# A change to a kernel

A Trainium2 kernel in raw Bass. Each change is traced through the code before it is run; then its result is given, and at the end why.

## The inputs

The reference program's inputs, by name, type and shape:

~~~text
x: float32 [4, 256, 256]
itok_BxS_13_99985: int32 [4, 256]
ctx_2048: float32 [4, 256, 256]
L0_attn_Wq: float32 [256, 256]
L0_attn_Wk: float32 [256, 256]
L0_attn_Wv: float32 [256, 256]
L0_attn_Wo: float32 [256, 256]
L0_attn_Wg1: float32 [256, 16]
L0_attn_Wg2: float32 [16, 256]
L0_attn_norm_weight: float32 [256]
L0_ffn_conv_w: float32 [256, 2]
L0_ffn_Wq: float32 [256, 128]
L0_ffn_Wk: float32 [256, 128]
L0_ffn_Wv: float32 [256, 256]
L0_ffn_Wg: float32 [256, 256]
L0_ffn_router_w: float32 [16, 16, 2]
L0_ffn_Wout: float32 [256, 256]
~~~

## The kernel

This version passes the check below. Parts that the changes do not touch are left out, as marked.

~~~python
from contextlib import ExitStack
import numpy as np
import concourse.bass as bass
from concourse import mybir
ALU = mybir.AluOpType
ACT = mybir.ActivationFunctionType
AX = mybir.AxisListType
F32 = mybir.dt.float32
I32 = mybir.dt.int32
P = 128
B, S, D = 4, 256, 256
TILES = B * S // P
KT = D // P
H, HD = 16, 16
HK = 8
L = B
E = 4
VOCAB = 12500
PER_EXPERT = VOCAB // E
LN_EPS, RMS_EPS = 1e-5, 1e-6
C_IDENT = 0
C_CAUSAL = C_IDENT + P
C_ROPE = C_CAUSAL + P
# ... lines 24 to 30 stand in the diff
C_END = C_SLOT + P
SLOTS = 7
ITEMS = [(0, 2), (2, 4), (4, 6), (6, 7)]
GROUPS = [(0, 0, 2), (0, 2, 4), (1, 0, 2), (1, 2, 3), (1, 3, 4)]
LATE = len(GROUPS) - 2
def shape_constants():
    c = np.zeros((P, C_END), np.float32)
    p = np.arange(P)
# ... lines 39 to 47 stand in the diff
        ang = (positions.astype(np.float32)[:, None] * theta[None, :]).astype(np.float64)
        cos, sin = np.cos(ang), np.sin(ang)
        return np.stack([np.concatenate([cos, cos], -1), np.concatenate([-sin, sin], -1)], 1)
    for half in range(2):
        c[:, C_ROPE + half * 2 * HD:C_ROPE + (half + 1) * 2 * HD] = rope(p + P * half, HD).reshape(P, -1)
# ... lines 53 to 61 left out
def decoder_block(nc, x, tokens, ctx, wq, wk, wv, wo, wg1, wg2, norm_w, conv_w, fwq, fwk, fwv, fwg, router, fwout,
                  consts, out):
    stack = ExitStack()
    with stack:
        def sb(name, shape, dt=F32):
            return stack.enter_context(nc.sbuf_tensor(name, shape, dt))
        bank = [stack.enter_context(nc.psum_tensor(f"bank{i}", [P, 512], F32)) for i in range(8)]
        made = {}
        def S_(name):
            if name not in made:
                made[name] = stack.enter_context(nc.semaphore(name))
            return made[name]
        con = sb("con", [P, C_END])
        x_sb = sb("x_sb", [P, TILES, D])
# ... lines 76 to 84 stand in the diff
        ctxT = sb("ctxT", [P, E, KT, D])
        slot_w = sb("slot_w", [P, SLOTS, KT, D])
# ... lines 87 to 97 left out
        before = sb("before", [P, 2, E - 1, SLOTS])
# ... lines 99 to 106 left out
        gate = sb("gate", [P, TILES, D])
        qk = sb("qk", [P, 2, 2 * D])
        rcos = sb("rcos", [P, 2, 2 * D])
        rsin = sb("rsin", [P, 2, 2 * D])
# ... lines 111 to 117 stand in the diff
        og = sb("og", [P, 4, D])
# ... lines 119 to 130 left out
        xs = sb("xs", [P, SLOTS, D])
        xsT = sb("xsT", [P, 2, KT, 2, P])
        zsil = rcos
        aT = rsin[:, :, :].rearrange("p b (s f n) -> p b s f n", s=2, f=KT)
        ys = qkr
        yg = sb("yg", [P, L, D])
# ... lines 137 to 143 stand in the diff
        ys_d = [nc.dram_tensor(f"ys_d{c}", (SLOTS * P, D), F32) for c in range(2)]
# ... lines 145 to 147 left out
        after = qx[:, :, :, :, :].rearrange("p b k h n -> p (b k h n)")
# ... lines 149 to 178 left out
        ident = con[:, C_IDENT:C_IDENT + P]
        causal = con[:, C_CAUSAL:C_CAUSAL + P]
        rope_c = con[:, C_ROPE:C_ROPE + 4 * HD].rearrange("p (f c d) -> p f c d", f=2, c=2)
        decay = con[:, C_DECAY:C_DECAY + 2 * H].rearrange("p (c h) -> p c h", c=2)
        rope2 = con[:, C_ROPE2:C_ROPE2 + L * 2 * HK].rearrange("p (l c d) -> p l c d", l=L, c=2)
# ... lines 184 to 189 stand in the diff
            return ap.rearrange("p (h e) -> p h e", e=e)
        def two(ap):
# ... lines 192 to 197 stand in the diff
            return 7 if j >= L and j % 2 else 2
# ... lines 199 to 206 left out
        def _(eng):
            eng.dma_start(con[:, :], consts).then_inc(S_("consts_in"), 16)
            for g in range(TILES // 2):
                if g == 1:
                    eng.dma_start(w_v[:, :, :], rows(wv)).then_inc(S_("wv_in"), 16)
# ... lines 212 to 214 left out
            eng.dma_start(w_o[:, :, :], rows(wo)).then_inc(S_("wo_in"), 16)
            eng.dma_start(ctx_sb[:, :, :, :], ctx.rearrange("e (k p) d -> p e k d", p=P)).then_inc(S_("ctx_in"), 16)
            eng.dma_start(f_w1[:, :, 0:128], rows(fwq)).then_inc(S_("f_in"), 16)
            eng.dma_start(f_w1[:, :, 384:512], rows(fwk)).then_inc(S_("f_in"), 16)
            eng.dma_start(f_w1[:, :, 128:384], rows(fwv)).then_inc(S_("f_in"), 16)
            eng.dma_start(f_w2[:, :, 0:D], rows(fwg)).then_inc(S_("f_in"), 16)
            eng.dma_start(f_out[:, :, :], rows(fwout)).then_inc(S_("f_in"), 16)
            eng.dma_start(cw[:, :, :], rows(conv_w)).then_inc(S_("f_in"), 16)
            eng.dma_start(rt[:, :, :, :].rearrange("p h e r -> p (h e r)"),
                          router.rearrange("h e r -> (h e r)").partition_broadcast(P)).then_inc(S_("f_in"), 16)
# ... lines 225 to 267 stand in the diff
                    for qk_ in range(2):
                        eng.tensor_tensor(
                            heads(rope_tab[:, half, cs, qk_ * D:(qk_ + 1) * D]),
                            rope_c[:, half, cs, :].unsqueeze(1).to_broadcast([P, H, HD]),
                            decay[:, qk_, :].unsqueeze(2).to_broadcast([P, H, HD]),
                            ALU.mult).then_inc(S_("rope_tab"), 1)
            def sine_part(i):
                eng.wait_ge(S_("rope_tab"), 4 * (i // L + 1))
                if i >= 2:
                    eng.wait_ge(S_("roped"), i - 1)
# ... lines 278 to 320 left out
            def ln_scale(n, i):
                ln_rstd(n, i)
                eng.wait_ge(S_(f"ln{n}_rstd"), 2 * i + 2)
                eng.tensor_scalar(shift[:, n, i:i + 1], agg[:, n, i, 0:1], rstd[:, n, i:i + 1], -1.0,
                                  ALU.mult, ALU.mult).then_inc(S_(f"ln{n}_shift"), 1)
# ... lines 326 to 490 left out
            root_of_last(3)
# ... lines 492 to 501 stand in the diff
               .then_inc(S_("tok_in"), 16)
            def silu_qk(i):
                eng.wait_ge(S_("qk_made"), i + 1)
                if i >= 2:
                    eng.wait_ge(S_("roped"), i - 1)
                eng.activation(qk[:, i % 2, :], bank[0][:, :], ACT.Silu).then_inc(S_("qk_silu"), 1)
            def copy_v(i):
# ... lines 509 to 511 left out
                if i >= 3:
                    eng.wait_ge(S_("o_made"), 4 * (i - 2))
                    eng.wait_ge(S_("state_made"), min(i - 2, L))
                eng.activation(v_sb[:, i % 3, :, 0:HD], heads(bank[1][:, 0:D]), ACT.Copy).then_inc(S_("v_copied"), 1)
            def expand_q(i):
                eng.wait_ge(S_("qkT_made"), i + 1)
                if i >= 2:
                    eng.wait_ge(S_("scores_made"), 4 * (i - 1))
                    eng.wait_ge(S_("o_made"), 4 * (i - 1))
# ... lines 521 to 531 stand in the diff
                    eng.wait_ge(S_("o_ms"), i - 1)
                eng.activation(osq[:, i % 2, :], og[:, i % 4, :], ACT.Square).then_inc(S_("o_squared"), 1)
            def scale1(i):
                eng.wait_ge(S_("ln0_shift"), i + 1)
                eng.activation(h1[:, i, :], x1[:, i % 2, :], ACT.Identity, bias=shift[:, 0, i:i + 1],
                               scale=rstd[:, 0, i:i + 1]).then_inc(S_("h1_done"), 1)
# ... lines 538 to 541 left out
            def copy_ctxT(n):
                eng.wait_ge(S_("ctxT_made"), n + 1)
                eng.activation(ctxT[:, n, :, :], bank[3 + n % 2][:, :].rearrange("p (k d) -> p k d", k=KT), ACT.Copy)\
                   .then_inc(S_("ctxT_copied"), 1)
            def copy_oT(i):
# ... lines 547 to 549 left out
                eng.activation(oT[:, i % 2, :], bank[5][:, :], ACT.Copy).then_inc(S_("oT_copied"), 1)
            def copy_onT(i):
                eng.wait_ge(S_("onT_made"), i + 1)
# ... lines 553 to 561 stand in the diff
                if i == 0:
                    for n in range(E):
                        copy_ctxT(n)
                if i + 1 < TILES:
# ... lines 566 to 576 left out
            def copy_xsT(n):
                s0, s1 = ITEMS[n % len(ITEMS)]
                eng.wait_ge(S_("xsT_made"), n + 1)
                if n >= 2:
                    eng.wait_ge(S_("z_made"), n - 1)
                eng.activation(xsT[:, n % 2, :, 0:s1 - s0, :],
                               bank[7][:, :].rearrange("p (k s n) -> p k s n", k=KT, s=2)[:, :, 0:s1 - s0, :], ACT.Copy)\
                   .then_inc(S_("xsT_copied"), 1)
            def silu_z(n):
                s0, s1 = ITEMS[n % len(ITEMS)]
# ... lines 587 to 592 stand in the diff
                s0, s1 = ITEMS[n % len(ITEMS)]
# ... lines 594 to 600 stand in the diff
                              ys[:, n % 2, 0:(s1 - s0) * D].rearrange("p (s d) -> p s d", d=D))\
                   .then_inc(S_(f"ys_stored{n % len(ITEMS)}"), 16)
# ... lines 603 to 612 left out
            def copy_step(j):
                l, c = j % L, j // L
                eng.wait_ge(S_("f2_made"), j + 1)
                eng.activation(fd[:, c, l, :], bank[5][:, D:D + H], ACT.Copy).then_inc(S_("d_copied"), 1)
# ... lines 617 to 625 left out
                eng.activation(fv[:, c, l, :], bank[6][:, P:3 * P], ACT.Copy).then_inc(S_("fv_copied"), 1)
# ... lines 627 to 649 left out
            def step_in(j):
                silu_conv(j)
                if j % L < L - 1:
# ... lines 653 to 673 stand in the diff
            copy_ctxT(0)
# ... lines 675 to 716 left out
            scale1(3)
            copy_oT(6)
            square_o(6)
            copy_onT(4)
            copy_oT(7)
            copy_xsT(0)
            square_o(7)
            copy_onT(5)
            scale1(4)
            copy_xsT(1)
            silu_z(0)
            copy_xsT(2)
            copy_onT(6)
            scale1(5)
            copy_xsT(3)
            silu_z(1)
            copy_ys(0)
            copy_onT(7)
            scale1(6)
            silu_z(2)
            copy_ys(1)
            copy_ys(2)
            scale1(7)
            silu_z(3)
            copy_ys(3)
            copy_xsT(4)
            silu_z(4)
            scale2(0)
            copy_xsT(5)
# ... lines 746 to 799 left out
            finish(6)
# ... lines 801 to 815 stand in the diff
                ins.then_inc(S_("dve_chain"), 1)
                eng.wait_ge(S_("dve_chain"), chain[0])
            def mark_experts():
# ... lines 819 to 826 left out
                eng.tensor_copy(onehot[:, :, :, E - 1], ge[:, :, :, E - 2]).then_inc(S_("onehot"), 1)
            def place_tokens():
# ... lines 829 to 848 left out
                eng.tensor_copy(slot_e[:, :, :], slot_f[:, :, :]).then_inc(S_("slots_known"), 1)
            def inverse_root(dst, src, n, scale, eps, done):
# ... lines 851 to 853 left out
                for step in range(3):
                    link(eng.scalar_tensor_tensor(out=a, in0=v, scalar=-0.5, in1=dst, op0=ALU.mult, op1=ALU.mult))
                    link(eng.tensor_tensor(a, a, dst, ALU.mult))
                    last = eng.scalar_tensor_tensor(out=dst, in0=a, scalar=1.5, in1=dst, op0=ALU.add, op1=ALU.mult)
                    if step < 2:
                        link(last)
                last.then_inc(S_(done), 1)
# ... lines 861 to 865 left out
            def rope_add(i):
                eng.wait_ge(S_("cosine"), i + 1)
                eng.wait_ge(S_("sine"), 2 * i + 2)
                if i >= 2:
                    eng.wait_ge(S_("qkT_made"), i - 1)
                    eng.wait_ge(S_("kT_made"), i - 1)
                    eng.wait_ge(S_("state_made"), min(i - 1, L))
                eng.tensor_tensor(qkr[:, i % 2, :], rcos[:, i % 2, :], rsin[:, i % 2, :], ALU.add)\
                   .then_inc(S_("roped"), 1)
            def mask_scores(i, g):
                eng.wait_ge(S_("scores_made"), 4 * i + g + 1)
                if i >= 2:
                    eng.wait_ge(S_("o_made"), 4 * (i - 1))
                eng.tensor_tensor(probs[:, i % 2, 4 * g:4 * g + 4, :],
                                  bank[3 + g % 2][:, :].rearrange("p (h n) -> p h n", h=4),
# ... lines 881 to 896 stand in the diff
                eng.wait_ge(S_("o_squared"), i + 1)
                if i >= 4 and i % 2 == 0:
                    eng.wait_ge(S_("o_rstd"), i // 2 - 1)
                eng.tensor_reduce(oms[:, i // 2 % 2, i % 2, :], heads(osq[:, i % 2, :]), AX.X, ALU.add)\
# ... lines 901 to 912 left out
            def residual1(i):
                eng.wait_ge(S_("wo_made"), i + 1)
                if i >= 2:
                    eng.wait_ge(S_("h1_done"), i - 1)
                eng.tensor_tensor(x1[:, i % 2, :], bank[6][:, D:2 * D], x_sb[:, i, :], ALU.add)\
                   .then_inc(S_("ln0_sum"), 1)
                ln_stats(0, i, x1[:, i % 2, :])
# ... lines 920 to 927 left out
            def centre_values(k):
                eng.wait_ge(S_("wd"), KT)
                link(eng.tensor_reduce(wv_sum[:, k, :], heads(f_w1[:, k, 128:384]), AX.X, ALU.add))
                eng.scalar_tensor_tensor(out=heads(f_w1[:, k, 128:384]),
                                         in0=wv_sum[:, k, :].unsqueeze(2).to_broadcast([P, H, HD]),
                                         scalar=-1.0 / HD, in1=heads(f_w1[:, k, 128:384]),
                                         op0=ALU.mult, op1=ALU.add).then_inc(S_("wv_centred"), 1)
# ... lines 935 to 958 left out
            def activate(n):
                s0, s1 = ITEMS[n % len(ITEMS)]
# ... lines 961 to 1002 left out
            def pair_weights(g):
# ... lines 1004 to 1013 left out
                eng.tensor_tensor(wg, sm, coef[:, 0:n * H].rearrange("p (l h) -> p l h", l=n).unsqueeze(2)
                                  .to_broadcast([P, n, l1, H]), ALU.mult).then_inc(S_("weights"), 1)
            def weigh_pairs(g):
# ... lines 1017 to 1021 left out
                for l in range(l0, l1):
                    a, b = pair(l), pair(l + 1)
                    eng.tensor_tensor(amat[:, a * H:b * H].rearrange("p (m h) -> p m h", h=H),
                                      dots[:, a * H:b * H].rearrange("p (m h) -> p m h", h=H),
                                      wg[:, l - l0, 0:l + 1, :], ALU.mult).then_inc(S_("amat"), 1)
# ... lines 1027 to 1069 left out
            def residual3(g):
                c, l0, l1 = GROUPS[g]
                eng.wait_ge(S_("fout_made"), L * c + l1)
                for l in range(l0, l1):
                    j = L * c + l
                    if j >= 4:
                        eng.wait_ge(S_("out_done"), j - 3)
                    eng.tensor_tensor(x3[:, j % 4, :], bank[4][:, (l - l0) * D:(l - l0 + 1) * D], h2[:, j, :],
# ... lines 1078 to 1087 stand in the diff
            copy_xT(4)
            copy_xT(5)
# ... lines 1090 to 1168 left out
            residual1(4)
            gate_o(7)
            sum_o(7)
            root_o(3)
            residual1(5)
            activate(0)
            residual1(6)
            activate(1)
            activate(2)
            residual1(7)
            activate(3)
            residual2(0)
            residual2(1)
            activate(4)
# ... lines 1183 to 1239 left out
        def _(eng):
            def transpose2(dst, src):
                for k in range(KT):
                    last = eng.transpose(dst[:, k * P:(k + 1) * P], src[:, k * P:(k + 1) * P], ident)
                return last
            def project(dst, lhsT, w):
# ... lines 1246 to 1257 stand in the diff
                eng.wait_ge(S_(f"x_in{t // 2}"), 16)
# ... lines 1259 to 1271 stand in the diff
                else:
                    eng.wait_ge(S_("qk_silu"), i)
                eng.wait_ge(S_("xT_copied"), max(i, 1) + 1)
                project(bank[0][:, :], xT[:, :, i * P:(i + 1) * P], w_qk[:, :, :]).then_inc(S_("qk_made"), 1)
            def proj_v(i):
# ... lines 1277 to 1280 left out
                if i >= 3:
# ... lines 1282 to 1306 stand in the diff
            def scores(i, f):
                eng.wait_ge(S_("q_expanded"), 4 * i + 4)
                eng.wait_ge(S_("kT_copied"), i + 1)
                for half in range(2):
                    done = 4 * i + 2 * f + half
                    if done >= 2:
# ... lines 1313 to 1320 stand in the diff
                if g == 0:
# ... lines 1322 to 1338 stand in the diff
                                      probs[:, i % 2, h, :], start=(i < L), stop=True)
                last.then_inc(S_("o_made"), 1)
            def make_state(i):
# ... lines 1342 to 1349 stand in the diff
                eng.wait_ge(S_("oT_copied"), i + 1)
                eng.wait_ge(S_("v_copied"), min(i + 3, TILES))
                if i:
                    eng.wait_ge(S_("gated"), i)
                for g in range(4):
                    last = eng.transpose(bank[1][:, g * P:(g + 1) * P], oT[:, i % 2, g * P:(g + 1) * P], ident)
                last.then_inc(S_("o_back"), 1)
# ... lines 1357 to 1364 stand in the diff
                    for r in range(KT):
                        last = eng.transpose(bank[3 + n % 2][:, k * D + r * P:k * D + (r + 1) * P],
                                             ctx_sb[:, n, r, k * P:(k + 1) * P], ident)
                last.then_inc(S_("ctxT_made"), 1)
            def rank_tokens():
# ... lines 1370 to 1373 left out
                eng.wait_ge(S_("xT_copied"), TILES)
# ... lines 1375 to 1377 left out
                for b in range(B):
                    last = eng.matmul(bank[6][:, n:n + m], ones[:, :], flat[:, b * m:(b + 1) * m],
                                      start=(b == 0), stop=(b == B - 1))
                last.then_inc(S_("ranked"), 1)
# ... lines 1382 to 1404 left out
            def transpose_on(i):
                eng.wait_ge(S_("o_normed"), i + 1)
                if i:
                    eng.wait_ge(S_("ln0_sum"), i)
                else:
                    eng.wait_ge(S_("pos"), 1)
                transpose2(bank[6], on[:, i % 2, :]).then_inc(S_("onT_made"), 1)
            def project_o(i):
                if i == 0:
                    eng.wait_ge(S_("wo_scaled"), 2)
                eng.wait_ge(S_("onT_copied"), i + 1)
                project(bank[6][:, D:2 * D], onT[:, i % 2, :, :], w_o[:, :, :]).then_inc(S_("wo_made"), 1)
            def turn_slots(n):
                c, m = n // len(ITEMS), n % len(ITEMS)
                s0, s1 = ITEMS[m]
                eng.wait_ge(S_(f"xs_in{m}"), 16 * (c + 1))
                if n:
                    eng.wait_ge(S_("xsT_copied"), n)
                else:
                    eng.wait_ge(S_("kT_copied"), TILES)
                for q in range(s0, s1):
                    for k in range(KT):
                        a = (2 * k + q - s0) * P
                        last = eng.transpose(bank[7][:, a:a + P], xs[:, q, k * P:(k + 1) * P], ident)
                last.then_inc(S_("xsT_made"), 1)
            def slots_up(n):
# ... lines 1431 to 1438 stand in the diff
                    eng.wait_ge(S_(f"slot_w{q}"), 16 * (c + 1))
                    for f in range(KT):
                        a = (2 * (q - s0) + f) * P
                        for k in range(KT):
                            last = eng.matmul(bank[0][:, a:a + P], slot_w[:, q, k, f * P:(f + 1) * P],
                                              xsT[:, n % 2, k, q - s0, :], start=(k == 0), stop=(k == KT - 1))
                last.then_inc(S_("z_made"), 1)
            def slots_down(n):
# ... lines 1447 to 1459 stand in the diff
                eng.wait_ge(S_("h2_done"), j + 1)
                if j == 0:
                    eng.wait_ge(S_("q_expanded"), 4 * TILES)
                elif j <= L:
# ... lines 1464 to 1466 left out
                else:
                    eng.wait_ge(S_("conv"), 2 * (j - 1))
                    eng.wait_ge(S_("prev"), prev_of(j - 1))
                    if j == L + 1:
                        eng.wait_ge(S_("xsT_copied"), 2 * len(ITEMS))
                transpose2(bank[h2_bank(j)], h2[:, j, :]).then_inc(S_("h2T_made"), 1)
            def project_step(j):
# ... lines 1474 to 1477 left out
                else:
                    eng.wait_ge(S_("turned"), 4 * KT * 3)
                    eng.wait_ge(S_("wd"), 2)
                    eng.wait_ge(S_("oT_copied"), TILES)
                n = D + H + (P if l < 3 else 0)
                project(bank[5][:, 0:n], uT[:, j % 2, :, :], f_w2[:, :, 0:n]).then_inc(S_("f2_made"), 1)
                if j:
                    eng.wait_ge(S_("fv_copied"), j)
                else:
                    eng.wait_ge(S_("wv_centred"), 2)
                    eng.wait_ge(S_("ln0_sum"), TILES)
                project(bank[6][:, :], uT[:, j % 2, :, :], f_w1[:, :, :]).then_inc(S_("f1_made"), 1)
                if l < 2:
# ... lines 1491 to 1493 left out
                    elif j == L:
                        eng.wait_ge(S_("activated"), 2 * len(ITEMS))
# ... lines 1496 to 1499 left out
            def transpose_f(g):
# ... lines 1501 to 1504 left out
                else:
                    eng.wait_ge(S_("gated"), TILES)
# ... lines 1507 to 1509 left out
            def project_out(g):
# ... lines 1511 to 1513 left out
                    eng.wait_ge(S_("ln2_sum"), L * c + l0)
# ... lines 1515 to 1550 stand in the diff
            turn_q(2)
# ... lines 1552 to 1638 left out
            attend(7, 2)
            attend(7, 3)
            project_o(4)
            turn_back(7)
            turn_slots(0)
            transpose_on(5)
            turn_slots(1)
            slots_up(0)
            project_o(5)
            turn_slots(2)
            turn_slots(3)
            transpose_on(6)
            slots_up(1)
            project_o(6)
            slots_down(0)
            transpose_on(7)
            slots_up(2)
            slots_down(1)
            project_o(7)
            slots_down(2)
            slots_up(3)
            slots_down(3)
            turn_slots(4)
            slots_up(4)
            turn_slots(5)
            transpose_h2(0)
            slots_down(4)
# ... lines 1666 to 1701 left out
def kernel(**inputs):
# ... lines 1703 to 1708 left out
    for name in _INS:
        a = _np.ascontiguousarray(inputs[name])
        arrays[f"in_{name}"] = a
        args.append(nc.dram_tensor(f"in_{name}", a.shape, _mybir.dt.from_np(a.dtype), kind="ExternalInput").ap())
    c = shape_constants()
    arrays["shape_constants"] = c
    args.append(nc.dram_tensor("shape_constants", c.shape, _mybir.dt.float32, kind="ExternalInput").ap())
    args.append(nc.dram_tensor("out", (B, S, D), _mybir.dt.float32, kind="ExternalOutput").ap())
# ... lines 1717 to 1719 left out
~~~

## The check

Each version is built for the chip and then run in the instruction-level simulator with its race detector on. The run must end, and the outputs must be finite and agree with the reference within bounds. A version can fail by a data race, a semaphore race, a deadlock, NaN or inf, wrong values, a read of memory that it has not written, or a refusal by the build. The simulator fills memory that was never written with NaN and refuses most reads of bytes that still belong to an earlier tile.

## Change 1, to the kernel above

~~~diff
--- before.py
+++ after.py
@@ -24,7 +24,7 @@
 C_DECAY = C_ROPE + 2 * 2 * HD
 C_HEAD = C_DECAY + 2 * H
 C_CHUNK = C_HEAD + 4
-C_ROPE2 = C_CHUNK + 2 * KT
+C_ROPE2 = C_CHUNK + H
 C_TRIL = C_ROPE2 + L * 2 * HK
 C_POW = C_TRIL + L * L * H
 C_SLOT = C_POW + 1
@@ -39,9 +39,8 @@
     c[:, C_IDENT:C_IDENT + P] = np.eye(P)
     c[:, C_CAUSAL:C_CAUSAL + P] = p[None, :] >= p[:, None]
     slope = 2.0 ** (-8.0 * (np.arange(H) + 1.0) / H)
-    for f in range(KT):
-        for half in range(2):
-            c[:, C_CHUNK + 2 * f + half] = np.exp(-slope * P)[f * (H // KT) + p // HD] * (p // 64 == half)
+    for h in range(H):
+        c[:, C_CHUNK + h] = np.exp(-slope * P)[h] * (p // HD == h % (H // KT))
     def rope(positions, dim):
         half = dim // 2
         theta = (np.float32(10000.0) ** (-2.0 * np.arange(half, dtype=np.float32) / np.float32(dim))).astype(np.float32)
@@ -76,9 +75,9 @@
         xT = sb("xT", [P, KT, B * S])
         w_qk = sb("w_qk", [P, KT, 2 * D])
         w_v = sb("w_v", [P, KT, D])
-        w_g1 = sb("w_g1", [P, KT, HD])
-        w_g2 = sb("w_g2", [HD, D])
-        w_g = sb("w_g", [P, KT, D])
+        w_g1 = sb("w_g1", [P, KT, 32])
+        w_g2 = sb("w_g2", [64, D])
+        xg = sb("xg", [64, 2, 2, P])
         w_o = sb("w_o", [P, KT, D])
         nw = sb("nw", [P, KT])
         ctx_sb = sb("ctx_sb", [P, E, KT, D])
@@ -111,7 +110,8 @@
         qkr = sb("qkr", [P, 2, 2 * D])
         v_sb = sb("v_sb", [P, 3, H, 32])
         qx = sb("qx", [P, 2, KT, 4, P])
-        kT = sb("kT", [P, 2, KT, P])
+        qp = sb("qp", [P, 2, KT, P])
+        kT = sb("kT", [P, 3, KT, P])
         probs = sb("probs", [P, 2, H, P])
         state = sb("state", [P, B, KT, D])
         oT = sb("oT", [P, 2, 512])
@@ -137,7 +137,6 @@
         spare = yg[:, :, :].rearrange("p l n -> p (l n)")
         rt = spare[:, 0:512].rearrange("p (h e r) -> p h e r", h=H, r=2)
         wk_sin = spare[:, 512:768].rearrange("p (k n) -> p k n", k=KT)
-        w_g1T = spare[0:HD, 768:1024]
         rdiff = sb("rdiff", [P, D])
         wv_sum = sb("wv_sum", [P, KT, H])
         xs_d = [nc.dram_tensor(f"xs_d{c}", (SLOTS * P, D), F32) for c in range(2)]
@@ -184,6 +183,7 @@
         tril = con[:, C_TRIL:C_TRIL + L * L * H].rearrange("p (l m h) -> p l m h", l=L, m=L)
         half_neg = con[:, C_POW:C_POW + 1]
         count = con[:, C_SLOT:C_SLOT + P]
+        chunk = con[:, C_CHUNK:C_CHUNK + H]
         def rows(w):
             return w.rearrange("(k p) n -> p k n", p=P)
         def heads(ap, e=HD):
@@ -192,6 +192,8 @@
             return ap.rearrange("p (k n) -> p k n", k=KT)
         def x_bank(t):
             return t if t < 2 else 6 + t % 2
+        def y_bank(n):
+            return 3 if n >= len(ITEMS) else 0
         def pool_pairs(l):
             return (l + 1) // 2
         def h2_bank(j):
@@ -225,43 +227,62 @@
             eng.wait_ge(S_("zeros"), 2)
             for c in range(2):
                 eng.dma_start(xs_d[c][:, :].rearrange("(s q) d -> q s d", q=P), xs[:, :, :]).then_inc(S_("xs_zeroed"), 16)
+            chosen = []
             def expert_of(c, s):
                 return eng.value_load(slot_e[0:1, c, s:s + 1], min_val=0, max_val=E - 1)
             def fetch_expert(s, e):
                 eng.dma_start(slot_w[:, s, :, :], ctxT[:, bass.ds(e, 1), :, :].rearrange("p o k n -> p (o k) n"))\
                    .then_inc(S_(f"slot_w{s}"), 16)
-            def load_slots(c, m):
-                s0, s1 = ITEMS[m]
-                eng.wait_ge(S_(f"scattered{c}"), 16 * L)
-                if c:
-                    eng.wait_ge(S_("xsT_made"), m + 1)
-                eng.dma_start(xs[:, s0:s1, :], xs_d[c][s0 * P:s1 * P, :].rearrange("(s q) d -> q s d", q=P))\
-                   .then_inc(S_(f"xs_in{m}"), 16)
-            eng.wait_ge(S_("slots_known"), 1)
-            eng.wait_ge(S_("ctxT_copied"), E)
-            for s in range(SLOTS):
+            def fetch_first(s):
+                if s == 0:
+                    eng.wait_ge(S_("slots_known"), 1)
+                    eng.wait_ge(S_("ctxT_copied"), E)
                 fetch_expert(s, expert_of(0, s))
-            for m in range(len(ITEMS)):
-                load_slots(0, m)
-            chosen = [expert_of(1, s) for s in range(SLOTS)]
-            for m in range(len(ITEMS)):
-                if m == len(ITEMS) - 1:
-                    for k in range(len(ITEMS)):
-                        load_slots(1, k)
+            def choose_second():
+                eng.wait_ge(S_("slots_known"), 1)
+                for s in range(SLOTS):
+                    chosen.append(expert_of(1, s))
+            def fetch_second(m):
                 eng.wait_ge(S_("y_made"), m + 1)
                 for s in range(*ITEMS[m]):
                     fetch_expert(s, chosen[s])
-            for j in range(TILES):
+            def load_first(m):
+                s0, s1 = ITEMS[m]
+                eng.wait_ge(S_("scattered0"), 16 * L)
+                eng.dma_start(xs[:, s0:s1, :], xs_d[0][s0 * P:s1 * P, :].rearrange("(s q) d -> q s d", q=P))\
+                   .then_inc(S_(f"xs_in{m}"), 16)
+            def load_second(m):
+                s0, s1 = ITEMS[m]
+                eng.wait_ge(S_("scattered1"), 16 * L)
+                eng.wait_ge(S_("xsT_made"), m + 1)
+                eng.dma_start(xs[:, s0:s1, :], xs_d[1][s0 * P:s1 * P, :].rearrange("(s q) d -> q s d", q=P))\
+                   .then_inc(S_(f"xs_in{m}"), 16)
+            def store_out(j):
                 c, b = j // L, j % L
                 eng.wait_ge(S_("out_done"), j + 1)
                 eng.dma_start(out[b, c * P:(c + 1) * P, :], y[:, j, :]).then_inc(S_("stored"), 16)
+            for s in range(SLOTS):
+                fetch_first(s)
+            for m in range(len(ITEMS)):
+                load_first(m)
+            choose_second()
+            for m in range(len(ITEMS) - 1):
+                fetch_second(m)
+            for m in range(len(ITEMS)):
+                load_second(m)
+            fetch_second(len(ITEMS) - 1)
+            for j in range(TILES):
+                store_out(j)
             eng.wait_ge(S_("stored"), 16 * TILES)
         @block.gpsimd
         def _(eng):
             def clear():
+                eng.memset(w_g1[:, :, :], 0.0).then_inc(S_("wg_zeros"), 1)
+                eng.memset(w_g2[:, :], 0.0).then_inc(S_("wg_zeros"), 1)
                 eng.memset(v_sb[:, :, :, :], 0.0).then_inc(S_("zeros"), 1)
                 eng.memset(xs[:, :, :], 0.0).then_inc(S_("zeros"), 1)
                 eng.memset(ones[:, :], 1.0).then_inc(S_("ones"), 1)
+                eng.memset(state[:, :, :, :], 0.0).then_inc(S_("state_zeros"), 1)
             def rope_table(half):
                 eng.wait_ge(S_("consts_in"), 16)
                 for cs in range(2):
@@ -492,10 +513,12 @@
             root_of_last(4)
         @block.scalar
         def _(eng):
-            eng.dma_start(w_g1[:, :, :], rows(wg1)).then_inc(S_("wg1_in"), 16)
-            eng.dma_start(w_g2[:, :], wg2).then_inc(S_("wg2_in"), 16)
             eng.dma_start(w_qk[:, :, 0:D], rows(wq)).then_inc(S_("wqk_in"), 16)
             eng.dma_start(w_qk[:, :, D:2 * D], rows(wk)).then_inc(S_("wqk_in"), 16)
+            eng.wait_ge(S_("wg_zeros"), 2)
+            eng.dma_start(w_g1[:, :, 0:HD], rows(wg1), allow_slow_non_contiguous=True).then_inc(S_("wg1_in"), 16)
+            for half in range(2):
+                eng.dma_start(w_g2[32 * half:32 * half + HD, :], wg2).then_inc(S_("wg2_in"), 16)
             eng.dma_start(nw[:, :], norm_w.rearrange("(k p) -> p k", p=P), allow_slow_non_contiguous=True)\
                .then_inc(S_("wo_in"), 16)
             eng.dma_start(tok_c[:, :, :], tokens.rearrange("b (c p) -> p b c", p=P), allow_slow_non_contiguous=True)\
@@ -521,11 +544,13 @@
                 for n in range(4):
                     eng.activation(qx[:, i % 2, :, n, :], two(bank[2][:, 0:2 * P]), ACT.Copy,
                                    scale=con[:, C_HEAD + n:C_HEAD + n + 1]).then_inc(S_("q_expanded"), 1)
+                if i >= L:
+                    eng.activation(qp[:, i % 2, :, :], two(bank[2][:, 0:2 * P]), ACT.Copy).then_inc(S_("q_plain"), 1)
             def copy_kT(i):
                 eng.wait_ge(S_("kT_made"), i + 1)
-                if i >= 2:
-                    eng.wait_ge(S_("scores_made"), 4 * (i - 1))
-                eng.activation(kT[:, i % 2, :, :], two(bank[7][:, 0:D]), ACT.Copy).then_inc(S_("kT_copied"), 1)
+                if i >= 3:
+                    eng.wait_ge(S_("scores_made"), 4 * (i - 2))
+                eng.activation(kT[:, i % 3, :, :], two(bank[7][:, 0:D]), ACT.Copy).then_inc(S_("kT_copied"), 1)
             def square_o(i):
                 eng.wait_ge(S_("gated"), i + 1)
                 if i >= 2:
@@ -553,9 +578,15 @@
                 if i >= 2:
                     eng.wait_ge(S_("wo_made"), i - 1)
                 eng.activation(onT[:, i % 2, :, :], two(bank[6][:, 0:D]), ACT.Copy).then_inc(S_("onT_copied"), 1)
-            def sigmoid_gate(t):
-                eng.wait_ge(S_("gate_made"), t + 1)
-                eng.activation(gate[:, t, :], bank[4 + t % 2][:, 0:D], ACT.Sigmoid).then_inc(S_("gate_sig"), 1)
+            def copy_low(c):
+                eng.wait_ge(S_("low_made"), c + 1)
+                eng.activation(xg[:, c, :, :], two(bank[3][0:64, c * D:(c + 1) * D]), ACT.Copy)\
+                   .then_inc(S_("low_copied"), 1)
+            def sigmoid_gate(c):
+                eng.wait_ge(S_("gate_made"), c + 1)
+                for half in range(2):
+                    eng.activation(gate[:, L * c:L * c + L, :].rearrange("p (m a) n -> p a m n", a=2)[:, half, :, :],
+                                   two(bank[4 + half][:, :]), ACT.Sigmoid).then_inc(S_("gate_sig"), 1)
             def attention_round(i):
                 expand_q(i)
                 copy_kT(i)
@@ -587,6 +618,8 @@
                 eng.wait_ge(S_("z_made"), n + 1)
                 if n >= 2:
                     eng.wait_ge(S_("activated"), n - 1)
+                else:
+                    eng.wait_ge(S_("roped"), TILES)
                 eng.activation(zsil[:, n % 2, 0:(s1 - s0) * D], bank[0][:, 0:(s1 - s0) * D], ACT.Silu)\
                    .then_inc(S_("z_silu"), 1)
             def copy_ys(n):
@@ -594,7 +627,11 @@
                 eng.wait_ge(S_("y_made"), n + 1)
                 if n >= 2:
                     eng.wait_ge(S_(f"ys_stored{(n - 2) % len(ITEMS)}"), 16 * ((n - 2) // len(ITEMS) + 1))
-                eng.activation(ys[:, n % 2, 0:(s1 - s0) * D], bank[3][:, 0:(s1 - s0) * D], ACT.Copy)\
+                if n == 0:
+                    eng.wait_ge(S_("qkT_made"), TILES)
+                    eng.wait_ge(S_("kT_made"), TILES)
+                    eng.wait_ge(S_("state_made"), L)
+                eng.activation(ys[:, n % 2, 0:(s1 - s0) * D], bank[y_bank(n)][:, 0:(s1 - s0) * D], ACT.Copy)\
                    .then_inc(S_("ys_copied"), 1)
                 eng.wait_ge(S_("ys_copied"), n + 1)
                 eng.dma_start(ys_d[n // len(ITEMS)][s0 * P:s1 * P, :].rearrange("(s q) d -> q s d", q=P),
@@ -653,21 +690,17 @@
                     keep_prev(j)
             copy_v(0)
             silu_qk(0)
-            sigmoid_gate(0)
             silu_qk(1)
-            sigmoid_gate(1)
-            sigmoid_gate(2)
             copy_kT(0)
             silu_qk(2)
-            sigmoid_gate(3)
             expand_q(0)
+            copy_low(0)
+            sigmoid_gate(0)
+            copy_low(1)
+            sigmoid_gate(1)
             silu_qk(3)
             copy_v(1)
-            sigmoid_gate(4)
-            sigmoid_gate(5)
             expand_q(1)
-            sigmoid_gate(6)
-            sigmoid_gate(7)
             copy_kT(1)
             silu_qk(4)
             copy_v(2)
@@ -801,15 +834,9 @@
             finish(7)
         @block.vector
         def _(eng):
-            def copy_wg1T():
-                eng.wait_ge(S_("wg1T_made"), 1)
-                eng.tensor_copy(w_g1T[:, :], bank[2][0:HD, 0:D]).then_inc(S_("wg1T_copied"), 1)
             def copy_xT(t):
                 eng.wait_ge(S_("xT_made"), t + 1)
                 eng.tensor_copy(xT[:, :, t * P:(t + 1) * P], two(bank[x_bank(t)][:, 0:2 * P])).then_inc(S_("xT_copied"), 1)
-            def copy_wg():
-                eng.wait_ge(S_("wg_made"), 1)
-                eng.tensor_copy(w_g[:, :, :].rearrange("p k n -> p (k n)"), bank[3][:, :]).then_inc(S_("wg_copied"), 1)
             chain = [0]
             def link(ins):
                 chain[0] += 1
@@ -881,16 +908,16 @@
                                   causal.unsqueeze(1).to_broadcast([P, 4, P]), ALU.mult).then_inc(S_("probs"), 1)
             def decay_state(b):
                 eng.wait_ge(S_("state_made"), b + 1)
-                for f in range(KT):
-                    for half in range(2):
-                        n, a = 2 * f + half, half * P
-                        eng.tensor_scalar(state[:, b, f, a:a + P], bank[7][:, n * P:(n + 1) * P],
-                                          con[:, C_CHUNK + n:C_CHUNK + n + 1], None, ALU.mult).then_inc(S_("state"), 1)
+                eng.wait_ge(S_("state_zeros"), 1)
+                eng.tensor_tensor(heads(state[:, b, :, :].rearrange("p f n -> p (f n)"), 32)[:, :, 0:HD],
+                                  heads(bank[7][:, 0:D]), chunk.unsqueeze(2).to_broadcast([P, H, HD]), ALU.mult)\
+                   .then_inc(S_("state"), 1)
             def gate_o(i):
                 eng.wait_ge(S_("o_back"), i + 1)
                 if i >= 4:
                     eng.wait_ge(S_("o_normed"), i - 3)
                     eng.wait_ge(S_("o_squared"), i - 3)
+                eng.wait_ge(S_("gate_sig"), 2 * (i // L) + 2)
                 eng.tensor_tensor(heads(og[:, i % 4, :]), heads(bank[1][:, :], 32)[:, :, 0:HD],
                                   heads(gate[:, i, :]), ALU.mult).then_inc(S_("gated"), 1)
             def sum_o(i):
@@ -1078,10 +1105,8 @@
                                       ALU.add).then_inc(S_("ln2_sum"), 1)
                 for l in range(l0, l1):
                     ln_stats(2, L * c + l, x3[:, l, :])
-            copy_wg1T()
             copy_xT(0)
             copy_xT(1)
-            copy_wg()
             copy_xT(2)
             copy_xT(3)
             mark_experts()
@@ -1246,12 +1271,6 @@
                 for k in range(KT):
                     last = eng.matmul(dst, lhsT[:, k, :], w[:, k, :], start=(k == 0), stop=(k == KT - 1))
                 return last
-            def turn_wg1():
-                eng.wait_ge(S_("consts_in"), 16)
-                eng.wait_ge(S_("wg1_in"), 16)
-                for k in range(KT):
-                    last = eng.transpose(bank[2][0:HD, k * P:(k + 1) * P], w_g1[:, k, :], ident)
-                last.then_inc(S_("wg1T_made"), 1)
             def transpose_x(t):
                 if t == 0:
                     eng.wait_ge(S_("consts_in"), 16)
@@ -1259,13 +1278,6 @@
                 if t >= 4:
                     eng.wait_ge(S_("xT_copied"), t - 1)
                 transpose2(bank[x_bank(t)], x_sb[:, t, :]).then_inc(S_("xT_made"), 1)
-            def make_wg():
-                eng.wait_ge(S_("wg2_in"), 16)
-                eng.wait_ge(S_("wg1T_copied"), 1)
-                for k in range(KT):
-                    last = eng.matmul(bank[3][:, k * D:(k + 1) * D], w_g1T[:, k * P:(k + 1) * P], w_g2[:, :],
-                                      start=True, stop=True)
-                last.then_inc(S_("wg_made"), 1)
             def proj_qk(i):
                 if i == 0:
                     eng.wait_ge(S_("wqk_in"), 32)
@@ -1282,25 +1294,39 @@
                     eng.wait_ge(S_("gated"), i - 2)
                 eng.wait_ge(S_("xT_copied"), max(i, 1) + 1)
                 project(bank[1][:, 0:D], xT[:, :, i * P:(i + 1) * P], w_v[:, :, :]).then_inc(S_("v_made"), 1)
-            def proj_gate(t):
-                if t == 0:
-                    eng.wait_ge(S_("wg_copied"), 1)
-                eng.wait_ge(S_("xT_copied"), t + 1)
-                if t >= 2:
-                    eng.wait_ge(S_("gate_sig"), t - 1)
-                project(bank[4 + t % 2][:, 0:D], xT[:, :, t * P:(t + 1) * P], w_g[:, :, :]).then_inc(S_("gate_made"), 1)
+            def gate_low(c):
+                eng.wait_ge(S_("wg1_in"), 16)
+                eng.wait_ge(S_("xT_copied"), L * (c + 1))
+                if c:
+                    eng.wait_ge(S_("low_copied"), 1)
+                for b in range(L):
+                    t = L * c + b
+                    for k in range(KT):
+                        last = eng.matmul(bank[3][32 * (b % 2):32 * (b % 2) + 32, c * D + b // 2 * P:c * D + (b // 2 + 1) * P],
+                                          w_g1[:, k, :], xT[:, k, t * P:(t + 1) * P],
+                                          start=(k == 0), stop=(k == KT - 1))
+                last.then_inc(S_("low_made"), 1)
+            def proj_gate(c):
+                eng.wait_ge(S_("wg2_in"), 32)
+                eng.wait_ge(S_("low_copied"), c + 1)
+                if c:
+                    eng.wait_ge(S_("gate_sig"), 2)
+                for m in range(2):
+                    for half in range(2):
+                        rows_ = slice(32 * half, 32 * half + 32)
+                        last = eng.matmul(bank[4 + half][:, m * D:(m + 1) * D], xg[rows_, c, m, :], w_g2[rows_, :],
+                                          start=True, stop=True)
+                last.then_inc(S_("gate_made"), 1)
             def turn_q(i):
                 eng.wait_ge(S_("roped"), i + 1)
                 if i:
                     eng.wait_ge(S_("q_expanded"), 4 * i)
-                else:
-                    eng.wait_ge(S_("wg1T_copied"), 1)
                 transpose2(bank[2], qkr[:, i % 2, 0:D]).then_inc(S_("qkT_made"), 1)
             def turn_k(i):
                 eng.wait_ge(S_("roped"), i + 1)
                 if i:
                     eng.wait_ge(S_("kT_copied"), i)
-                    eng.wait_ge(S_("state"), 2 * KT * min(i, L))
+                    eng.wait_ge(S_("state"), min(i, L))
                 else:
                     eng.wait_ge(S_("xT_copied"), TILES)
                 transpose2(bank[7], qkr[:, i % 2, D:2 * D]).then_inc(S_("kT_made"), 1)
@@ -1313,8 +1339,9 @@
                         eng.wait_ge(S_("probs"), done - 1)
                     else:
                         eng.wait_ge(S_("ctxT_copied"), 4)
+                        eng.wait_ge(S_("gate_sig"), 4)
                     rows_ = slice(64 * half, 64 * half + 64)
-                    eng.matmul(bank[3 + half][:, :], kT[rows_, i % 2, f, :],
+                    eng.matmul(bank[3 + half][:, :], kT[rows_, i % 3, f, :],
                                qx[rows_, i % 2, f, :, :].rearrange("p h n -> p (h n)"),
                                start=True, stop=True).then_inc(S_("scores_made"), 1)
             def attend(i, g):
@@ -1322,17 +1349,15 @@
                     if i:
                         eng.wait_ge(S_("oT_copied"), i)
                     else:
-                        eng.wait_ge(S_("gate_sig"), TILES)
+                        eng.wait_ge(S_("gate_sig"), 4)
                     eng.wait_ge(S_("v_copied"), i + 1)
                     if i >= L:
-                        eng.wait_ge(S_("state"), 2 * KT * (i - L + 1))
+                        eng.wait_ge(S_("state"), i - L + 1)
+                        eng.wait_ge(S_("q_plain"), i - L + 1)
                 eng.wait_ge(S_("probs"), 4 * i + g + 1)
                 if i >= L:
-                    for n in range(4):
-                        h = 4 * g + n
-                        eng.matmul(bank[5][32 * n:32 * n + 32, g * P:(g + 1) * P],
-                                   state[:, i - L, h // 8, 32 * (h % 8):32 * (h % 8) + 32],
-                                   qx[:, i % 2, h // 8, n, :], start=True, stop=False)
+                    eng.matmul(bank[5][:, g * P:(g + 1) * P], state[:, i - L, g // 2, P * (g % 2):P * (g % 2) + P],
+                               qp[:, i % 2, g // 2, :], start=True, stop=False)
                 for n in range(4):
                     h = 4 * g + n
                     last = eng.matmul(bank[5][32 * n:32 * n + 32, g * P:(g + 1) * P], v_sb[:, i % 3, h, :],
@@ -1342,8 +1367,8 @@
                 eng.wait_ge(S_("kT_copied"), i + 1)
                 eng.wait_ge(S_("v_copied"), i + 1)
                 for f in range(KT):
-                    last = eng.matmul(bank[7][:, f * D:(f + 1) * D], qkr[:, i % 2, D + f * P:D + (f + 1) * P],
-                                      v_sb[:, i % 3, 8 * f:8 * f + 8, :].rearrange("p h e -> p (h e)"),
+                    last = eng.matmul(bank[7][:, f * P:(f + 1) * P], qkr[:, i % 2, D + f * P:D + (f + 1) * P],
+                                      v_sb[:, i % 3, 8 * f:8 * f + 8, 0:HD],
                                       start=True, stop=True)
                 last.then_inc(S_("state_made"), 1)
             def turn_back(i):
@@ -1357,8 +1382,8 @@
             def turn_expert(n):
                 if n == 0:
                     eng.wait_ge(S_("ctx_in"), 16)
-                    eng.wait_ge(S_("gate_sig"), TILES)
-                    eng.wait_ge(S_("wg_copied"), 1)
+                    eng.wait_ge(S_("gate_sig"), 4)
+                    eng.wait_ge(S_("low_copied"), 2)
                 if n >= 2:
                     eng.wait_ge(S_("ctxT_copied"), n - 1)
                 for k in range(KT):
@@ -1431,8 +1456,10 @@
                 c, m = n // len(ITEMS), n % len(ITEMS)
                 s0, s1 = ITEMS[m]
                 eng.wait_ge(S_("xsT_copied"), n + 1)
-                if n:
+                if n > len(ITEMS):
                     eng.wait_ge(S_("activated"), n)
+                elif n:
+                    eng.wait_ge(S_("ys_copied"), n)
                 else:
                     eng.wait_ge(S_("qk_silu"), TILES)
                 for q in range(s0, s1):
@@ -1447,13 +1474,13 @@
                 m = n % len(ITEMS)
                 s0, s1 = ITEMS[m]
                 eng.wait_ge(S_("activated"), n + 1)
-                if n:
+                if n > len(ITEMS):
                     eng.wait_ge(S_("ys_copied"), n)
-                else:
+                elif n == len(ITEMS):
                     eng.wait_ge(S_("probs"), 4 * TILES)
                 for q in range(s0, s1):
                     for f in range(KT):
-                        last = eng.matmul(bank[3][:, (q - s0) * D:(q - s0 + 1) * D], aT[:, n % 2, q - s0, f, :],
+                        last = eng.matmul(bank[y_bank(n)][:, (q - s0) * D:(q - s0 + 1) * D], aT[:, n % 2, q - s0, f, :],
                                           slot_w[:, q, f, :], start=(f == 0), stop=(f == KT - 1))
                 last.then_inc(S_("y_made"), 1)
             def transpose_h2(j):
@@ -1515,36 +1542,30 @@
                 for l in range(l0, l1):
                     project(bank[4][:, (l - l0) * D:(l - l0 + 1) * D], fT[:, l - l0, :, :], f_out[:, :, :])\
                         .then_inc(S_("fout_made"), 1)
-            turn_wg1()
             transpose_x(0)
             transpose_x(1)
-            make_wg()
             proj_v(0)
             transpose_x(2)
             transpose_x(3)
             proj_qk(0)
             transpose_x(4)
             transpose_x(5)
-            proj_gate(0)
             proj_qk(1)
             transpose_x(6)
             transpose_x(7)
-            proj_gate(1)
-            proj_gate(2)
             turn_k(0)
             proj_qk(2)
-            proj_gate(3)
             turn_q(0)
             make_state(0)
             rank_tokens()
+            gate_low(0)
+            proj_gate(0)
+            gate_low(1)
+            proj_gate(1)
             proj_qk(3)
             turn_q(1)
             proj_v(1)
-            proj_gate(4)
-            proj_gate(5)
             proj_qk(4)
-            proj_gate(6)
-            proj_gate(7)
             turn_k(1)
             proj_v(2)
             turn_expert(0)
~~~

### Trace

1. Hunk list.
- Constants: C_CHUNK grows from 4 to H = 16 columns, and the fill becomes a mask per head.
- Buffers: w_g1 is padded to 32 columns and w_g2 to 64 rows. w_g and w_g1T go, xg and qp come, and kT gets 3 slots.
- Helpers: `chunk` and `y_bank` are added.
- Sync queue: the same transfers are regrouped into small functions.
- Pool: memsets of w_g1, w_g2 (wg_zeros) and state (state_zeros).
- Scalar: weight loads moved; q_plain, copy_low, two-step sigmoid_gate, waits in silu_z and copy_ys, new gate order.
- Vector: copy_wg1T and copy_wg removed; decay_state is one instruction; gate_o waits on gate_sig.
- Tensor: turn_wg1 and make_wg removed; gate_low and proj_gate by groups; attend, make_state, turn_expert, slots_up and slots_down changed; the early part of the order list changed.

2. Constants and state. `p // HD == h % (H // KT)` keeps rows of head h within its half f. In make_state the output of half f is 128 columns of bank 7, so `heads(bank[7][:, 0:D])` gives 16 heads of 16. decay_state writes h*32 + e for e below 16, and the padding columns come from the memset, waited for by `eng.wait_ge(S_("state_zeros"), 1)`. In attend, group g reads f = g // 2 and columns 128*(g % 2), which are heads 4g to 4g+3. The values agree.

3. Does the wide matmul in attend break accumulation? For i >= 4 it writes bank 5 columns g*128 onward on all 128 partitions with start=True. The four that follow, one per quadrant, have start False and add to the set bits. By the PSUM page of the Trainium skill, first_mm clears bits and not data, and the earlier groups in the bank are already complete. The sums stand.

4. Reuse of qp and kT. expand_q(i) waits for o_made 4*(i-1), which covers attend(i-2), the last reader of slot i % 2 of qp. copy_kT(i) waits for scores_made 4*(i-2), covering scores(i-3), the reader of slot i % 3. attend waits for q_plain i-L+1: 1 at i = 4, 4 at i = 7. Each count matches its producer.

5. Gate path. w_g1 and w_g2 are cleared, and the loads follow `eng.wait_ge(S_("wg_zeros"), 2)`. gate_low(c) puts token tile 4c+b in bank 3, partitions 32*(b % 2), columns c*256 + 128*(b // 2). copy_low moves 64 partitions to xg. proj_gate uses row tile 0 into bank 4 and row tile 32 into bank 5, so two row tiles never meet in one bank. sigmoid_gate writes tiles 4c + 2m + half, the same numbering.

6. Gate counts. gate_sig rises by 2 per c, 4 in all. proj_gate(1) waits for 2, scores and attend(0,0) for 4, gate_o for 2 or 4. Bank 3 is held until low_copied 2 in turn_expert. The removed bank 2 wait in turn_q(0) belonged to the removed copy_wg1T. On the queues, PE runs gate_low(0), proj_gate(0), gate_low(1), proj_gate(1), and ACT runs copy_low(0), sigmoid_gate(0), copy_low(1), sigmoid_gate(1) after expand_q(0), whose turn_q(0) precedes gate_low(0). No loop appears there.

7. Operand forms. make_state now streams `v_sb[:, i % 3, 8 * f:8 * f + 8, 0:HD]`, 8 runs of 16, into a 128-column output; the element counts agree, and the Trainium skill does not state a rule against a stepped moving operand. SBUF growth is about 3 KiB per partition; the total cannot be formed from the printed lines.

8. Sync queue. Order is fetch_first 0..6, load_first 0..3, choose_second, fetch_second 0..2, load_second 0..3, fetch_second(3), store_out. This is the old sequence, and the waits match it.

9. Expert bank sharing. y_bank(n) is 0 for n = 0..3, so z and y of the first four items share bank 0. slots_up was made to wait accordingly:
`if n > len(ITEMS): eng.wait_ge(S_("activated"), n)` / `elif n: eng.wait_ge(S_("ys_copied"), n)`.
For n = 1 the wait is ys_copied >= 1. Does anything supply that before PE reaches it? ys_copied is incremented by copy_ys, and copy_ys(0) first does `eng.wait_ge(S_("y_made"), n + 1)`, that is y_made >= 1. y_made is incremented at the end of slots_down.

10. Where is slots_down(0) on PE? The printed order is slots_up(0), project_o(5), turn_slots(2), turn_slots(3), transpose_on(6), slots_up(1), project_o(6), slots_down(0). The last hunk ends at turn_expert(0), near line 1550, so this later part of the list is unchanged. slots_up(1) therefore stands before slots_down(0) on one in-order instruction stream. The reorder window that the TensorE page of the Trainium skill describes pulls only weight loads ahead; matmuls stay in program order, and a blocked wait is not passed.

11. The cycle: slots_up(1) waits for ys_copied 1, from copy_ys(0), which waits for y_made 1, from slots_down(0), which is queued behind slots_up(1). ACT has a second one: its printed list runs silu_z(1) before copy_ys(0), and silu_z(1) waits for z_made 2, which slots_up(1) would give. Before the change slots_up(1) waited for activated 1, from activate(0), which needs z of item 0 alone, so that order ran.

12. Could any left-out line free it? An extra increment of ys_copied would have to stand outside copy_ys; the printed lines show only that one. Item 4 would have been sound, since slots_up(4) follows slots_down(3), as would the later items on banks 0 and 3.

13. copy_ys(0) and silu_z(0) and (1) also gained waits on roped, qkT_made, kT_made and state_made. All of these are produced by attention work ahead of the expert phase, so they add no cycle.

14. Weighing. The earlier hunks show no ordering hole or wrong index in the printed lines; the stepped operand of step 7 and hidden lines leave a small doubt. The cycle of steps 9 to 11 is independent of timing: PE stops at slots_up(1), then ACT at silu_z(1), then the sync queue, which waits on y_made. The forecast is that the run never ends, with deadlock as the first failure.

Verdict before the run: it deadlocks (chance of passing: 3 in 100).

### Result

The version deadlocked.

~~~text
DeadlockException: Deadlock detected!
simulate(): machine quiescent with 9 timeline(s) still parked — deadlock:
  Core 0: PE waits for ACT, ACT waits for PE.
  Core 0: PE is stuck at I-2822 (EventSemaphore, just before kernel.py:1470): ys_copied (Sem207) is 0 and must be >= 1. ACT I-1041 (Activation, kernel.py:634) would add 1, but comes 5 instructions after I-1033, where ACT is stuck; 7 more instructions would add to it.
  Core 0: ACT is stuck at I-1033 (Activation, kernel.py:613): z_made (Sem205) is 1 and must be >= 2. PE I-2831 (Matmult, kernel.py:1470) would add 1, but comes 8 instructions after I-2822, where PE is stuck; 6 more instructions would add to it.
  Core 0: PL is stuck at I-517 (TensorScalarPtr, kernel.py:315): ln0_stats (Sem141) is 6 and must be >= 7. DVE I-1723 (BNStatsAggregate, kernel.py:939) would add 1, but comes 3 instructions after I-1718, where DVE is stuck; 1 more instruction would add to it.
  Core 0: DVE is stuck at I-1718 (EventSemaphore, just before kernel.py:944): wo_made (Sem203) is 6 and must be >= 7. PE I-2834 (Matmult, kernel.py:1272) would add 1, but comes 10 instructions after I-2822, where PE is stuck; 1 more instruction would add to it.
  Core 0: SP is stuck at I-3171 (FusedRegOps, just before kernel.py:234): y_made (Sem125) is 0 and must be >= 1. PE I-2839 (Matmult, kernel.py:1483) would add 1, but comes 1
~~~

## Trying a fix

Steps 9 to 11 found it: PE's `ys_copied` stop is `slots_up(1)`. By line count, though, ACT's line 613 is `copy_xsT(3)`, not `silu_z(1)`. The change's wait on `ys_copied` needs each y in bank 0 copied before the next z; four list places break that. Reordering them keeps the sharing. The message is cut.

~~~diff
--- before.py
+++ after.py
@@ -762,11 +762,11 @@
             copy_onT(6)
             scale1(5)
+            copy_ys(0)
             copy_xsT(3)
             silu_z(1)
-            copy_ys(0)
             copy_onT(7)
             scale1(6)
+            copy_ys(1)
             silu_z(2)
-            copy_ys(1)
             copy_ys(2)
             scale1(7)
@@ -1670,10 +1670,10 @@
             turn_slots(3)
             transpose_on(6)
+            slots_down(0)
+            project_o(6)
             slots_up(1)
-            project_o(6)
-            slots_down(0)
             transpose_on(7)
+            slots_down(1)
             slots_up(2)
-            slots_down(1)
             project_o(7)
             slots_down(2)
~~~

`slots_down(0)` needs only `activate(0)`, so `copy_ys(0)` can release `slots_up(1)`, which then gives `copy_xsT(3)` its `z_made` 2. Items 1 to 3 repeat this, and `residual1(6)` still gets `project_o(6)`. Counts and memory stay the same. Left-out waits in `activate` could still close a cycle. `turn_q` does not wait for `q_plain`, so bank 2 rests on left-out order. Passing is likely. Chance of passing: 83 in 100.

The patched version passed the check.

The run confirms that the four reorderings end the deadlock; they were tested only together, and the patched version was not run on a chip. This cures the fault and keeps the bank sharing. Given up is running `slots_up(1)` and `slots_up(2)` ahead of the previous item's down projection, which the change's own wait on `ys_copied` excludes. That wait, rather than the bank alone, asks for each y to be copied before the next item's z. The left-out waits in `activate` closed no cycle. `turn_q` still has no wait for `q_plain`; whatever orders it after the new copy stands in left-out lines, and the check reported no race there.

## Why change 1 failed

The deciding rule is in the code and the message: a wait holds back what stands later on its engine. On PE only weight loads may move ahead, as step 10 says, so a chip should hang too (inferred, not run). In the passing kernel the same lists were safe because y stood in bank 3, and for bank 0 the second item's up projection waited for the first item's activation, not for its y.

The trace in hindsight. Steps 9 to 11 decided it. Step 14 is false where it stops ACT at `silu_z(1)`: `copy_xsT(3)` stands before it and already waits for `z_made` 2. The cycle through `silu_z(1)` in step 11 exists, but ACT does not get that far. Step 12's count holds: the message lists one adder plus 7 more, which is the eight `copy_ys` calls. Step 8 is slightly false: "the waits match it" overlooks that `choose_second` adds a second `slots_known` wait; it is already met there, so harmless. Step 4 checks the slots of qp but not bank 2, which the new copy reads after the last `q_expanded`. Step 7's growth recounts to 3248 bytes, as said; its open doubts about the stepped operand and space are settled for build and simulator only, since the program was built and the patched version, with those lines unchanged, passed.

To carry over. When a change replaces a wait, as here where two uses come to share a PSUM bank, follow the producer of the new wait back through every engine's call list. Neither it nor anything it needs may stand behind the waiter, or behind a call that needs the waiter's result.
